# Hand-over from routing to the expert phase: tile table built on chip, pad rows split over two queues and narrowed, waits regrouped, PE kept busy

A Trainium2 kernel in raw Bass, reviewed for correctness before it was run.

## The reference

~~~python
import numpy as np
import jax
import jax.numpy as jnp
def _softmax(x, axis=-1):
    return jax.nn.softmax(x, axis=axis)
def _gelu(x):
    return jax.nn.gelu(x, approximate=True)
def _silu(x):
    return jax.nn.silu(x)
def _sigmoid(x):
    return jax.nn.sigmoid(x)
def _layernorm(x, axis=-1, eps=1e-05):
    m = jnp.mean(x, axis=axis, keepdims=True)
    v = jnp.var(x, axis=axis, keepdims=True)
    return (x - m) / jnp.sqrt(v + eps)
def _scatter_add(tgt, idx, src, axis=0):
    return tgt.at[idx].add(src)
def _segment_sum(src, seg, n):
    return jax.ops.segment_sum(src, seg, n)
kernel_name = 'mk_gps_d1_gnn_r8_a491df'
def setup_inputs(seed: int=0):
    np.random.seed(seed)
    _w = jnp.asarray
    def _rec_inputs():
        import jax
        import jax.numpy as jnp
        _gk = jax.random.key(seed)
        x = -0.0003713 + 1 * jax.random.normal(jax.random.fold_in(_gk, 1), (6250, 256), jnp.float32)
        src = jax.random.randint(jax.random.fold_in(_gk, 2), (100000,), 0, 6250, jnp.int32)
        dst = jnp.minimum((6250 * jax.random.uniform(jax.random.fold_in(_gk, 3), (100000,)) ** 2.0).astype(jnp.int32), 49999)
        _o = jnp.argsort(dst, stable=True)
        src = src[_o]
        dst = dst[_o]
        return (x, src, dst)
    x, src, dst = _rec_inputs()
    def _L0_gnn_setup():
        import jax, jax.numpy as jnp
        import numpy as np
        N_NODES = 6250
        EPS = 1e-12
        key = jax.random.key(seed)
        k1, k2, k3 = jax.random.split(key, 3)
        d_in, d_out, n_edges = (256, 256, 100000)
        input_matrix = jax.random.normal(k1, (N_NODES, d_in), dtype=jnp.float32)
        adjacency_coo_matrix = jax.random.randint(k2, (2, n_edges), 0, N_NODES, dtype=jnp.int64)
        W = jax.random.normal(k3, (2 * d_in, d_out), dtype=jnp.float32) * (1.0 / np.sqrt(2 * d_in))
        b = jnp.zeros((d_out,), dtype=jnp.float32)
        return {'input_matrix': input_matrix, 'adjacency_coo_matrix': adjacency_coo_matrix, 'W': W, 'b': b}
    _L0_gnn_all = _L0_gnn_setup()
    _L0_gnn_in = {k: v for k, v in _L0_gnn_all.items() if k in ('W', 'b')}
    del _L0_gnn_all
    def _L0_mix_setup():
        import jax, jax.numpy as jnp
        import numpy as np
        DIM = 256
        HEADS = 4
        DIM_HEAD = 32
        NUM_MEM = 4
        HIDDEN = HEADS * DIM_HEAD
        SCALE = DIM_HEAD ** (-0.5)
        def rmsnorm(x, g):
            n = jnp.linalg.norm(x, axis=-1, keepdims=True)
            return x / jnp.maximum(n, 1e-12) * g * x.shape[-1] ** 0.5
        key = jax.random.key(seed)
        ks = jax.random.split(key, 8)
        B, N = (4, 2048)
        return {'x': jax.random.normal(ks[0], (B, N, DIM), jnp.float32), 't': jax.random.normal(ks[1], (B,), jnp.float32), 'w_qkv': jax.random.normal(ks[2], (DIM, 3 * HIDDEN), jnp.float32) * 0.02, 'mem_kv': jax.random.normal(ks[3], (2, HEADS, DIM_HEAD, NUM_MEM), jnp.float32), 'w_out': jax.random.normal(ks[4], (HIDDEN, DIM), jnp.float32) * 0.02, 'b_out': jnp.zeros((DIM,), jnp.float32), 'g_out': jnp.ones((DIM,), jnp.float32), 'g_pre': jnp.ones((DIM,), jnp.float32)}
    _L0_mix_all = _L0_mix_setup()
    _L0_mix_in = {k: v for k, v in _L0_mix_all.items() if k in ('t', 'w_qkv', 'mem_kv', 'w_out', 'b_out', 'g_out', 'g_pre')}
    del _L0_mix_all
    def _L0_ffn_setup():
        import jax, jax.numpy as jnp
        import numpy as np
        TOP_K = 2
        LN_EPS = 1e-05
        key = jax.random.key(seed)
        ks = jax.random.split(key, 8)
        B, S, D, E, H = (16, 1024, 256, 8, 1024)
        x = jax.random.normal(ks[0], (B, S, D), dtype=jnp.float32)
        Wr = jax.random.normal(ks[1], (D, E), dtype=jnp.float32) * 0.1
        br = jnp.zeros((E,), dtype=jnp.float32)
        ln_g = jnp.ones((E, D), dtype=jnp.float32)
        ln_b = jnp.zeros((E, D), dtype=jnp.float32)
        W1 = jax.random.normal(ks[2], (E, D, H), dtype=jnp.float32) * (1.0 / np.sqrt(D))
        b1 = jnp.zeros((E, H), dtype=jnp.float32)
        W2 = jax.random.normal(ks[3], (E, H, D), dtype=jnp.float32) * (1.0 / np.sqrt(H))
        b2 = jnp.zeros((E, D), dtype=jnp.float32)
        return {'x': x, 'Wr': Wr, 'br': br, 'ln_g': ln_g, 'ln_b': ln_b, 'W1': W1, 'b1': b1, 'W2': W2, 'b2': b2}
    _L0_ffn_all = _L0_ffn_setup()
    _L0_ffn_in = {k: v for k, v in _L0_ffn_all.items() if k in ('Wr', 'br', 'ln_g', 'ln_b', 'W1', 'b1', 'W2', 'b2')}
    del _L0_ffn_all
    return {'x': x, 'src': src, 'dst': dst, 'L0_gnn_W': _L0_gnn_in['W'], 'L0_gnn_b': _L0_gnn_in['b'], 'L0_mix_t': _L0_mix_in['t'], 'L0_mix_w_qkv': _L0_mix_in['w_qkv'], 'L0_mix_mem_kv': _L0_mix_in['mem_kv'], 'L0_mix_w_out': _L0_mix_in['w_out'], 'L0_mix_b_out': _L0_mix_in['b_out'], 'L0_mix_g_out': _L0_mix_in['g_out'], 'L0_mix_g_pre': _L0_mix_in['g_pre'], 'L0_ffn_Wr': _L0_ffn_in['Wr'], 'L0_ffn_br': _L0_ffn_in['br'], 'L0_ffn_ln_g': _L0_ffn_in['ln_g'], 'L0_ffn_ln_b': _L0_ffn_in['ln_b'], 'L0_ffn_W1': _L0_ffn_in['W1'], 'L0_ffn_b1': _L0_ffn_in['b1'], 'L0_ffn_W2': _L0_ffn_in['W2'], 'L0_ffn_b2': _L0_ffn_in['b2']}
def reference(x, src, dst, L0_gnn_W, L0_gnn_b, L0_mix_t, L0_mix_w_qkv, L0_mix_mem_kv, L0_mix_w_out, L0_mix_b_out, L0_mix_g_out, L0_mix_g_pre, L0_ffn_Wr, L0_ffn_br, L0_ffn_ln_g, L0_ffn_ln_b, L0_ffn_W1, L0_ffn_b1, L0_ffn_W2, L0_ffn_b2):
    import jax
    import jax.numpy as jnp
    def _L0_gnn_ref(input_matrix, adjacency_coo_matrix, W, b):
        import jax, jax.numpy as jnp
        import numpy as np
        N_NODES = 6250
        EPS = 1e-12
        src = adjacency_coo_matrix[0]
        dst = adjacency_coo_matrix[1]
        neigh_sum = jax.ops.segment_sum(input_matrix[src], dst, num_segments=N_NODES)
        deg = jax.ops.segment_sum(jnp.ones_like(dst, dtype=input_matrix.dtype), dst, num_segments=N_NODES)
        neigh_mean = neigh_sum / jnp.maximum(deg, 1.0)[:, None]
        h = jnp.concatenate([input_matrix, neigh_mean], axis=-1)
        out = jax.nn.relu(h @ W + b)
        norm = jnp.maximum(jnp.linalg.norm(out, axis=-1, keepdims=True), EPS)
        return out / norm
    def _L0_mix_ref(x, t, w_qkv, mem_kv, w_out, b_out, g_out, g_pre):
        import jax, jax.numpy as jnp
        import numpy as np
        DIM = 256
        HEADS = 4
        DIM_HEAD = 32
        NUM_MEM = 4
        HIDDEN = HEADS * DIM_HEAD
        SCALE = DIM_HEAD ** (-0.5)
        def rmsnorm(x, g):
            n = jnp.linalg.norm(x, axis=-1, keepdims=True)
            return x / jnp.maximum(n, 1e-12) * g * x.shape[-1] ** 0.5
        b, n, c = x.shape
        xn = rmsnorm(x, g_pre)
        qkv = xn @ w_qkv
        q, k, v = jnp.split(qkv, 3, axis=-1)
        def to_heads(z):
            return z.reshape(b, n, HEADS, DIM_HEAD).transpose(0, 2, 3, 1)
        q, k, v = map(to_heads, (q, k, v))
        mk = jnp.broadcast_to(mem_kv[0], (b, HEADS, DIM_HEAD, NUM_MEM))
        mv = jnp.broadcast_to(mem_kv[1], (b, HEADS, DIM_HEAD, NUM_MEM))
        k = jnp.concatenate([mk, k], axis=-1)
        v = jnp.concatenate([mv, v], axis=-1)
        q = jax.nn.softmax(q, axis=-2) * SCALE
        k = jax.nn.softmax(k, axis=-1)
        context = jnp.einsum('bhdn,bhen->bhde', k, v)
        out = jnp.einsum('bhde,bhdn->bhen', context, q)
        out = out.transpose(0, 3, 1, 2).reshape(b, n, HIDDEN)
        out = rmsnorm(out @ w_out + b_out, g_out)
        return out + x
    def _L0_ffn_ref(x, Wr, br, ln_g, ln_b, W1, b1, W2, b2):
        import jax, jax.numpy as jnp
        import numpy as np
        TOP_K = 2
        LN_EPS = 1e-05
        B, S, D = x.shape
        N = B * S
        xt = x.reshape(N, D)
        logits = xt @ Wr + br
        probs = jax.nn.softmax(logits, axis=-1)
        top_p, top_idx = jax.lax.top_k(probs, TOP_K)
        weights = top_p / top_p.sum(axis=-1, keepdims=True)
        mu = xt.mean(axis=-1, keepdims=True)
        var = ((xt - mu) ** 2).mean(axis=-1, keepdims=True)
        xn = (xt - mu) * jax.lax.rsqrt(var + LN_EPS)
        xe = xn[None, :, :] * ln_g[:, None, :] + ln_b[:, None, :]
        h = jax.nn.gelu(jnp.einsum('end,edh->enh', xe, W1) + b1[:, None, :], approximate=False)
        y = jnp.einsum('enh,ehd->end', h, W2) + b2[:, None, :]
        y_tok = jnp.transpose(y, (1, 0, 2))
        sel = jnp.take_along_axis(y_tok, top_idx[:, :, None], axis=1)
        out = (weights[:, :, None] * sel).sum(axis=1)
        return out.reshape(B, S, D)
    edge_index = jnp.stack([src, dst])
    xn = _layernorm(x, axis=-1)
    x = x + _L0_gnn_ref(xn, edge_index, L0_gnn_W, L0_gnn_b) + _L0_mix_ref(xn[None], L0_mix_t, L0_mix_w_qkv, L0_mix_mem_kv, L0_mix_w_out, L0_mix_b_out, L0_mix_g_out, L0_mix_g_pre)[0]
    x = x + _L0_ffn_ref(_layernorm(x, axis=-1)[None], L0_ffn_Wr, L0_ffn_br, L0_ffn_ln_g, L0_ffn_ln_b, L0_ffn_W1, L0_ffn_b1, L0_ffn_W2, L0_ffn_b2)[0]
    return x
_drawn_inputs = setup_inputs
def setup_inputs(seed=0):
    import zlib
    import numpy as np
    out = dict(_drawn_inputs(seed))
    spreads = {'L0_gnn_b': (0.0, 0.8),
     'L0_mix_b_out': (0.0, 0.1),
     'L0_mix_g_out': (1.0, 0.2),
     'L0_mix_g_pre': (1.0, 0.6),
     'L0_ffn_br': (0.0, 0.1),
     'L0_ffn_ln_g': (1.0, 0.2),
     'L0_ffn_ln_b': (0.0, 0.344),
     'L0_ffn_b1': (0.0, 0.328),
     'L0_ffn_b2': (0.0, 0.1)}
    factors = {'L0_mix_w_qkv': 8.0, 'L0_mix_mem_kv': 8.0, 'L0_mix_w_out': 8.0}
    for name, (base, spread) in spreads.items():
        noise = np.random.default_rng([zlib.crc32(name.encode()), seed]).standard_normal(out[name].shape)
        drawn = base * np.exp(spread * noise) if base else spread * noise
        out[name] = jnp.asarray(drawn.astype(out[name].dtype))
    for name, factor in factors.items():
        out[name] = (out[name] * factor).astype(out[name].dtype)
    return out
~~~

## The kernel before

This version passed the check below.

Parts that the change does not touch are left out, as marked.

~~~python
from contextlib import ExitStack
import concourse.bass as bass
from concourse import mybir
F32 = mybir.dt.float32
BF16 = mybir.dt.bfloat16
F32R = mybir.dt.float32r
I32 = mybir.dt.int32
U32 = mybir.dt.uint32
ALU = mybir.AluOpType
ACT = mybir.ActivationFunctionType
AX = mybir.AxisListType.X
ds = bass.ds
P = 128
N = 6250
D = 256
DC = D // P
NT = (N + P - 1) // P
TAIL = N - (NT - 1) * P
EDGES = 100000
EROWS = 784
EFULL, EREST = EDGES // P, EDGES % P
EJ, EP = 7, EROWS // 7
NOWHERE = 1 << 20
STEPS_J = 7
STEP_BLOCK = 8
S_GROUP = 4
X_AHEAD = 8
LN_BUFS = 3
LN_UNITS = (NT + 1) // 2
BLOCKS = (EFULL + 1 + (NT - 1) + STEP_BLOCK - 1) // STEP_BLOCK
RT = 6
FIRST, SECOND = 3, 4
GROUP_AT = [0, FIRST] + list(range(FIRST + SECOND, NT, RT))
GROUP_LEN = [FIRST, SECOND] + [RT] * (len(GROUP_AT) - 2)
GROUPS = len(GROUP_AT)
ACCW = D + 2
HEADS, HD = 4, 32
HID = HEADS * HD
MEM = 4
SPLITS = 4
KVW = 2 * HID + 2
EXPERTS, HIDDEN = 8, 1024
HC = HIDDEN // P
MT = 2 * P
CAP = NT * P + MT
PADROW = EXPERTS * CAP
PAYW = 266
W_AT, ID_AT = D, D + EXPERTS
MOE_TILES = (2 * N + EXPERTS * (MT - 1)) // MT
MOE_PARTS = 4
OUT_ROWS = NT * P + P
EPS_LN = 1e-5
TINY = 1e-12
SCALE = HD ** -0.5
class Links:
    def __init__(self, eng, sem):
        self.eng, self.sem, self.count = eng, sem, 0
    def after(self, ins):
        self.count = self.count + 1
        ins.then_inc(self.sem, 1)
        self.eng.wait_ge(self.sem, self.count)
def until(eng, sem, value):
    if isinstance(value, int) and value <= 0:
        return
    eng.wait_ge(sem, value)
def stand_alone(eng, passed):
    eng.sem_inc(passed, 1)
def repeat(eng, links, body, first, end):
    start = links.count if links else 0
    body(first)
    if end - first <= 1:
        return
    per = (links.count - start) if links else 0
    with eng.Fori(first + 1, end) as i:
        if links:
            links.count = start + (i - first) * per if per else start
# ... lines 77 to 82 left out
def build_program(nc, x, src, dst, gnn_W, gnn_b, w_qkv, mem_kv, w_out, b_out, g_out, g_pre,
                  Wr, br, ln_g, ln_b, W1, b1, W2, b2, out):
    ctx = ExitStack()
    with ctx:
        def sb(name, shape, dt=F32):
            return ctx.enter_context(nc.sbuf_tensor(name, shape, dt))
        def shared(name, shape):
            with nc.sbuf_tensor(name + "_lent", shape, F32) as lent:
                pass
            return lent, sb(name, shape)
        def sem(name):
            return ctx.enter_context(nc.semaphore(name))
        def dram(name, shape, dt=F32):
            return nc.dram_tensor(name, shape, dt, kind="Internal").ap()
        edges_d = dram("edges_d", (EROWS, 2, P), I32)
        z_d = dram("z_d", (NT * P, D))
        xnT_d = dram("xnT_d", (NT, P, D))
        bu_d = dram("bu_d", (NT, P, 2 * D))
        kept_d = dram("kept_d", (EROWS, 2, P), I32)
        step_d = dram("step_d", (P * STEPS_J,))
        bucket_d = dram("bucket_d", (PADROW + MT, PAYW))
        w2hi_d = dram("w2hi_d", (EXPERTS, P, HC * D))
        w2lo_d = dram("w2lo_d", (EXPERTS, P, HC * D))
        moetab_d = dram("moetab_d", (2, P), I32)
        w1s = sb("w1s", [P, EXPERTS * DC * HIDDEN])
        w2s, w2s_r = shared("w2s", [P, EXPERTS * HC * D])
        taken = {"a": 0, "b": 0, "c": 0}
        LATE = EXPERTS * HC * D // 2
        def lend(stage, n):
            at = taken[stage]
            taken[stage] += n
            if stage != "a":
                assert at + n <= EXPERTS * HC * D - LATE
                return w2s[:, LATE + at:LATE + at + n]
            if at + n <= LATE:
                return w2s[:, at:at + n]
# ... lines 119 to 140 left out
        ed_flat = lend("a", EJ * 2 * P)
        ed = ed_flat.bitcast(I32).rearrange("p (j k e) -> p j k e", j=EJ, k=2)
        steps_flat = lend("a", STEPS_J * 2 * P)
        steps_e = steps_flat.bitcast(I32).rearrange("p (j k e) -> p j k e", j=STEPS_J, k=2)
# ... lines 145 to 152 left out
        G = sb("G", [P, STEP_BLOCK, ACCW])
        S, S_r = shared("S", [P, 2, S_GROUP, P])
        S_flat = S[:, :, :, :].rearrange("p a b n -> p (a b n)")
        GW = STEP_BLOCK * ACCW
# ... lines 157 to 160 left out
        BUCKETS = NT + 1
# ... lines 162 to 169 left out
        QW = HC * D // SPLITS
# ... lines 171 to 219 left out
        PART = HIDDEN // MOE_PARTS
# ... lines 221 to 253 left out
        ecol = tiny2(STEPS_J)
        ecol_i = tiny2(STEPS_J).bitcast(I32)
        dcol = tiny2(STEPS_J)
        d128 = tiny2(STEPS_J)
# ... lines 258 to 272 left out
        rnB = tiny2(1)
        small3 = [xTs[:, :], edge_tabs[:, RT * PAYW:2 * P * STEPS_J]]
        used3 = [0, 0]
        def tiny3(*shape):
            n = 1
            for k in shape:
                n *= k
            k = 0 if used3[0] + n <= D else 1
            used3[k] += n
            assert used3[k] <= (D, 2 * P * STEPS_J - RT * PAYW)[k]
            v = small3[k][:, used3[k] - n:used3[k]]
            return v.rearrange("p (a b) -> p a b", b=shape[1]) if len(shape) == 2 else v
        rn, nrm, ss6, ratio, nbias, dl, e2, w1, w2 = (tiny3(RT) for _ in range(9))
        ve, sd, rsd = (tiny3(RT, 2) for _ in range(3))
        st6, lg, mx, ix = tiny3(RT, 6), tiny3(RT, 8), tiny3(RT, 8), tiny3(RT, 8)
        mv, ixf, posf = tiny3(RT, 2), tiny3(RT, 2), tiny3(RT, 2)
        posi = [tiny3(RT, 2).bitcast(I32) for _ in range(2)]
        tile_table = tiny3(2).bitcast(I32)
        padrow = G_flat[:, RT * D:RT * D + PAYW]
        small4 = sb("small4", [P, 6 * RT * EXPERTS])
        oh1, oh2, wv, wt, rk, pp = (small4[:, k * RT * EXPERTS:(k + 1) * RT * EXPERTS].rearrange("p (t e) -> p t e", e=EXPERTS)
                                    for k in range(6))
        picked = sb("picked", [P, RT, EXPERTS], BF16)
        dcnt = sb("dcnt", [P, EXPERTS])
        bank = [ctx.enter_context(nc.psum_tensor(f"bank{i}", [P, 512], F32)) for i in range(8)]
        x_bank, z_bank = bank[0:LN_BUFS], bank[LN_BUFS:2 * LN_BUFS]
        names = """consts_pool consts_dve kv_weights_in kv_weights acc_zeroed weights_in neigh_in dve_links act_links sort_links edges_written edges_in
            unsorted_mm unsorted_ready edges_kept row_in row_hot row_rank row_pos row_out bases_mm edges_in_again
            var_ready ln_sd ln_ready xn_ready xnT_mm xnT_ready z_mm z_ready z_copied
            sd_ready rstd_ready sel_ready qu_weights
            cmp_ready counts_ready ecol_ready step_rows_out drow_in steps_in stepsf_ready stepT_ready tables_ready
            s_built p_ready acc_done waits_passed
            xa_norm xaT_mm xa_ready xa_out kv_mm kv_act kv_dve kmaxT km_ready kmaxrowT kmaxrow_ready mk_exp ek_sub ek_exp ctx_mm
            ctx_ready ctxT_mm ctxT_ready M2_mm M2_ready
            xb_in sb_in s_made qu_mm qu_evac q_sub q_exp q_ready qT_mm qT_sb o_mm o_evac o_nrm bu_ready bu_out u_out
            w1_in w2raw_in w2_split w2_out bf_mm bf_evac fold_done b1_mm late_free w2_in
            y_ready nrm_ready x1_ready ve_ready sd_done scale_ready pay_x xT_mm xT_ready
            lg_mm pick_ready e2_ready rank_mm pay_ready
            mtab_cnt mtab_ready mtab_out moetab_in zrows
            pads_out xT2_mm xs_ready xe_free w1hi_ready w1_ready h_mm h_hi h_split l2_done ys_ready y_add""".split()
        s = {n: sem(n) for n in names}
        pair = {n: [sem(f"{n}{h}") for h in range(2)] for n in (
            "u_in", "b_in", "x1_out", "scattered",
            "xe_in", "w2l_in")}
        g_in = [[sem(f"g_in{h}{k}") for k in range(STEP_BLOCK // S_GROUP)] for h in range(2)]
        x_in = [sem(f"x_in{k}") for k in range(X_AHEAD)]
        UN = 8
        z_out = [sem(f"z_out{k}") for k in range(LN_BUFS)]
        def scattered_by(g):
            return 32 * sum(GROUP_LEN[g % 2:g + 1:2])
        SCATTERED = [scattered_by(GROUPS - 1 - (GROUPS - 1 - h) % 2) for h in range(2)]
        W1_FREE = [g for g in range(GROUPS) if GROUP_AT[g] * PAYW < w1_end][-1]
        def part(it, half):
            return 2 * it + half if it else 1
# ... lines 327 to 329 left out
        out_t = out.rearrange("(t p) d -> p t d", p=P)
        def moe_tiles(eng, links, body):
            def two(turn):
                body(2 * turn, 0)
                body(2 * turn + 1, 1)
            body(-1, 1)
            repeat(eng, links, two, 0, MOE_TILES // 2 - 1)
            body(MOE_TILES - 2, 0)
            body(MOE_TILES - 1, 1)
        def in_range(i, ahead):
            return not isinstance(i, int) or 0 <= i + ahead < MOE_TILES
        def expert_of(eng, t):
            return eng.value_load(moetab[0:1, ds(P + t, 1)], min_val=0, max_val=EXPERTS - 1)
        def w1_part(e, q):
            return w1s[:, ds(e * (DC * HIDDEN), DC * HIDDEN)].rearrange("p (k n) -> p k n", n=HIDDEN)[:, :, q * PART:(q + 1) * PART]
        def tiles_of(n):
            return 2 * n, 1 if n == LN_UNITS - 1 else 2
        def z_taken(eng, n):
            if n >= 0:
                eng.wait_ge(s["z_copied"], n // 2 + 1)
            if n >= 1:
                eng.wait_ge(s["z_ready"], (n + 1) // 2)
        def z_stored(eng):
            for k in range(LN_BUFS):
                eng.wait_ge(z_out[k], 16 * ((LN_UNITS - 1 - k) // LN_BUFS + 1))
        def load_w2(eng, first, end, done):
            for e in range(first, end):
                eng.dma_start(w2s_r[:, e * HC * D:(e + 1) * HC * D].bitcast(F32R), w2hi_d[e]).then_inc(done, 16)
        def split(eng, links, hi, lo, v):
            links.after(eng.tensor_copy(hi.bitcast(F32R), v))
            return eng.tensor_tensor(lo.bitcast(F32R), v, hi, ALU.subtract)
        SPLIT_AT = EXPERTS + 1
        SPLIT_END = SPLIT_AT + EXPERTS * SPLITS
        block = ctx.enter_context(nc.Block())
        @block.sync
        def _(sp):
            def load_x(n):
                t0, nt = tiles_of(n)
                until(sp, x_in[n % X_AHEAD], 16 * (n // X_AHEAD))
                if n < LN_UNITS - 1:
                    sp.dma_start(x_all[:, t0:t0 + nt, :], x_t[:, t0:t0 + nt, :]).then_inc(x_in[n % X_AHEAD], 16)
                else:
                    sp.dma_start(x_all[0:TAIL, NT - 1, :], x[(NT - 1) * P:N, :]).then_inc(x_in[n % X_AHEAD], 16)
            for n in range(4):
# ... lines 374 to 434 left out
            def io_split(t, q):
# ... lines 436 to 442 left out
                sp.dma_start(w2raw.rearrange("p (c n) -> p c n", n=D),
                             w2_parts[ds(e, 1), q].rearrange("o p c n -> p (o c) n")).then_inc(s["w2raw_in"], 16)
            io_b(0, first=True)
            sp.wait_ge(s["M2_ready"], 1)
            for t in range(1, SPLIT_AT):
# ... lines 448 to 453 left out
            def load_ub(g):
                u, b = (v[:, 0:GROUP_LEN[g], :] for v in ub_of[g])
                t0, nt = GROUP_AT[g], GROUP_LEN[g]
                sp.dma_start(u, bu_t[:, t0:t0 + nt, D:2 * D]).then_inc(pair["u_in"][g % 2], 16)
                sp.dma_start(b, bu_t[:, t0:t0 + nt, 0:D]).then_inc(pair["b_in"][g % 2], 16)
            load_ub(0)
            load_ub(1)
            for t in range(SPLIT_END + 1, NT - 1):
                io_b(t)
            io_b(NT - 1, last=True)
            store_b(NT - 1)
            sp.wait_ge(s["u_out"], 16 * NT)
            sp.wait_ge(s["bu_out"], 16 * NT)
            load_ub(2)
            load_ub(3)
            for g in range(GROUPS):
                t0, nt = GROUP_AT[g], GROUP_LEN[g]
                sp.wait_ge(s["x1_ready"], g + 1)
                sp.dma_start(out_t[:, t0:t0 + nt, :], acc[:, t0:t0 + nt, 0:D]).then_inc(pair["x1_out"][g % 2], 16)
                if 2 <= g <= GROUPS - 3:
                    if ub_of[g + 2] is ub_acc:
                        for k in (1, 2):
                            sp.wait_ge(pair["scattered"][k % 2], scattered_by(k))
                    load_ub(g + 2)
            sp.wait_ge(s["mtab_ready"], 1)
            sp.dma_start(moetab_d.rearrange("k p -> p k"), tile_table,
                         allow_slow_non_contiguous=True).then_inc(s["mtab_out"], 16)
            for e in range(EXPERTS):
                r = sp.value_load(padpos_i[0:1, e:e + 1], min_val=0, max_val=PADROW - MT)
                sp.dma_start(bucket_d[ds(r, MT), :].rearrange("(j p) w -> p j w", p=P),
                             padrow.rearrange("p (o w) -> p o w", o=1).to_broadcast([P, 2, PAYW])).then_inc(s["pads_out"], 16)
                if e == 2:
                    sp.wait_ge(s["mtab_out"], 16)
                    sp.dma_start(moetab[0:1, :], moetab_d.rearrange("(o k) p -> o (k p)", o=1)).then_inc(s["moetab_in"], 16)
            sp.wait_ge(s["zrows"], 16 * 3)
            sp.wait_ge(s["pads_out"], 16 * EXPERTS)
            for h in range(2):
                sp.wait_ge(pair["scattered"][h], SCATTERED[h])
            sp.wait_ge(s["moetab_in"], 16)
            def load_xe(t, h, turn):
                r = sp.value_load(moetab[0:1, ds(t, 1)], min_val=0, max_val=PADROW)
                until(sp, s["xe_free"], t - 1)
                sp.dma_start(xe[h], bucket_d[ds(r, MT), :].rearrange("(j p) w -> p j w", p=P)).then_inc(pair["xe_in"][h], 16)
            def load_xes(turn):
                for h in range(2):
                    load_xe(2 * turn + h, h, turn)
            repeat(sp, None, load_xes, 0, MOE_TILES // 2)
            sp.wait_ge(s["y_add"], 16 * 2 * MOE_TILES)
        @block.gpsimd
        def _(pool):
            def iota_f(ap, pattern, base, mult):
                return pool.iota(ap, pattern=pattern, base=base, channel_multiplier=mult, allow_small_or_imprecise_dtypes=True)
            iota_f(iota[:, :], [[1, P]], 0, 0)
            iota_f(pcol, [[0, 1]], 0, 1)
# ... lines 508 to 511 left out
            iota_f(iota8, [[1, EXPERTS]], 0, 0)
            iota_f(padpos, [[CAP, EXPERTS]], 0, 1)
            iota_f(idcol, [[P, NT]], 0, 1).then_inc(s["consts_pool"], 1)
            def sort_places():
                pool.wait_ge(s["unsorted_ready"], 2)
                with pool.If(pool.value_load(flag[0:1, 0:1], min_val=0, max_val=1) > 0):
                    def place(row):
                        pool.wait_ge(s["row_pos"], row + 1)
# ... lines 520 to 546 left out
            def scatters(g):
                pool.wait_ge(s["pay_ready"], g + 1)
                stand_alone(pool, s["waits_passed"])
                for tt in range(GROUP_LEN[g]):
                    t = GROUP_AT[g] + tt
                    n = TAIL if t == NT - 1 else P
                    for c in range(2):
                        pool.indirect_dma_start(out=bucket_d[:, :],
                                                out_offset=bass.IndirectOffsetOnAxis(ap=posi[g % 2][0:n, tt, c:c + 1], axis=0),
                                                in_=acc[0:n, t, :], in_offset=None).then_inc(pair["scattered"][g % 2], 16)
            pool.wait_ge(s["late_free"], 1)
            for j in range(2):
                pool.dma_start(bucket_d[PADROW + j * P:PADROW + (j + 1) * P, :], padrow).then_inc(s["zrows"], 16)
            pool.dma_start(out[NT * P:NT * P + P, :], padrow[:, 0:D]).then_inc(s["zrows"], 16)
            pool.wait_ge(s["w2_out"], 32 * EXPERTS * SPLITS)
            w2_after = {1: (2, 3), 2: (7,), 4: (6,), 5: (4, 5), 7: (0, 1)}
# ... lines 563 to 566 left out
            def load_w2l(t, g):
                e = expert_of(pool, t)
                if not isinstance(t, int) or t > 0:
                    pool.wait_ge(s["l2_done"], MOE_PARTS * t + 2 * g - 2)
                    stand_alone(pool, s["waits_passed"])
                n = HC * D // 2
                pool.dma_start(w2l[g].bitcast(F32R), w2lo_d[ds(e, 1), :, g * n:(g + 1) * n].rearrange("o p n -> (o p) n")
                               ).then_inc(pair["w2l_in"][g], 16)
            def add_y(t, par, j):
                pool.wait_ge(s["ys_ready"], t + 1)
                until(pool, s["y_add"], 16 * (2 * t + j))
                stand_alone(pool, s["waits_passed"])
                pool.indirect_dma_start(out=out[:, :], out_offset=bass.IndirectOffsetOnAxis(ap=nid[par][:, j:j + 1], axis=0),
                                        in_=ys[par][:, j, :], in_offset=None, compute_op=ALU.add).then_inc(s["y_add"], 16)
            for h in range(2):
                pool.wait_ge(pair["scattered"][h], SCATTERED[h])
            pool.wait_ge(s["moetab_in"], 16)
            def moe(i, par):
                for g in range(2):
                    if in_range(i, -1):
                        add_y(i - 1, 1 - par, g)
                    if in_range(i, 1):
                        load_w2l(i + 1, g)
            moe_tiles(pool, None, moe)
            for g in range(2):
                add_y(MOE_TILES - 1, 1, g)
        @block.scalar
        def _(act):
            L = Links(act, s["act_links"])
# ... lines 596 to 604 left out
            act.dma_start(next_first[0:EP - 2], dst[0:last].rearrange("(p n) -> p n", n=row)[1:EP - 1, 0:1],
                          allow_slow_non_contiguous=True).then_inc(s["edges_in"], 16)
            act.dma_start(next_first[EP - 2:EP - 1], dst[last:last + 1].rearrange("(p e) -> p e", p=1)).then_inc(s["edges_in"], 16)
            def unit_sd(n):
# ... lines 609 to 785 left out
            def r_pay(g):
                t0, nt = GROUP_AT[g], GROUP_LEN[g]
                act.wait_ge(s["scale_ready"], g + 1)
                act.wait_ge(pair["x1_out"][g % 2], 16 * (g // 2 + 1))
                for tt in range(nt):
                    x1 = acc[:, t0 + tt, 0:D]
# ... lines 792 to 807 left out
                act.wait_ge(s["pick_ready"], g + 1)
                act.activation(e2[:, 0:nt], dl[:, 0:nt], ACT.Exp).then_inc(s["e2_ready"], 1)
            r_relu(0)
            for g in range(GROUPS):
                r_sd(g)
                if g + 1 < GROUPS:
                    r_relu(g + 1)
                if g:
                    r_e2(g - 1)
                r_pay(g)
                r_xT(g)
            r_e2(GROUPS - 1)
            act.wait_ge(s["moetab_in"], 16)
            act.wait_ge(s["fold_done"], 2 * EXPERTS)
            for g in (W1_FREE - 1, W1_FREE):
                act.wait_ge(pair["scattered"][g % 2], scattered_by(g))
            def first_weights(t, q, e):
                act.activation(w1hi[:, :, q * PART:(q + 1) * PART].bitcast(F32R), w1_part(e, q), ACT.Copy).then_inc(s["w1hi_ready"], 1)
            def moe(i, par):
                if in_range(i, 2):
                    e = expert_of(act, i + 2)
                if in_range(i, 1):
                    act.wait_ge(s["xs_ready"], i + 2)
                for q in range(MOE_PARTS):
                    n = MOE_PARTS * (i + 1) + q
                    if in_range(i, 1):
                        act.wait_ge(s["h_mm"], n + 1)
                        until(act, s["h_split"], n - 1)
                        for k in range(2):
                            g = act.activation(raw[q % 2][:, k * MT:(k + 1) * MT], bank[q][:, k * MT:(k + 1) * MT], ACT.Gelu,
                                               bias=b1c[1 - par][:, 2 * q + k:2 * q + k + 1])
                        g.then_inc(s["act_links"], 1)
# ... lines 840 to 843 left out
                    if in_range(i, 1):
                        act.wait_ge(s["act_links"], gelu_done)
                        until(act, s["l2_done"], n - MOE_PARTS + 1)
                        act.activation(hhi[:, q * 2 * MT:(q + 1) * 2 * MT].bitcast(F32R), raw[q % 2], ACT.Copy).then_inc(s["h_hi"], 1)
            e0 = expert_of(act, 0)
            for q in range(MOE_PARTS):
# ... lines 850 to 852 left out
        def _(dve):
            L = Links(dve, s["dve_links"])
# ... lines 855 to 873 left out
            dve.wait_ge(s["consts_pool"], 1)
            dve.tensor_scalar(ident[:, :], iota[:, :], pcol, None, ALU.is_equal).then_inc(s["consts_dve"], 1)
            dve.tensor_scalar(before[:, :], iota[:, :], pcol, None, ALU.is_gt)
            for k in range(3):
# ... lines 878 to 920 left out
            def sort_edges():
                SL = Links(dve, s["sort_links"])
# ... lines 923 to 1084 left out
            L.after(dve.tensor_tensor(km1, km1, km2, ALU.max))
            dve.tensor_copy(kmaxb, km1.to_broadcast([P, HID])).then_inc(s["km_ready"], 1)
            dve.wait_ge(s["kmaxrowT"], 1)
            L.after(dve.tensor_copy(kmaxrow, bank[6][:, 0:P]))
# ... lines 1089 to 1173 left out
            def r_y(g):
                t0, nt = GROUP_AT[g], GROUP_LEN[g]
                dve.wait_ge(pair["u_in"][g % 2], 16 * (g // 2 + 1))
                for tt in range(nt):
                    y = acc[:, t0 + tt, 0:D]
# ... lines 1179 to 1182 left out
            def r_x1(g):
                t0, nt = GROUP_AT[g], GROUP_LEN[g]
                dve.wait_ge(s["nrm_ready"], g + 1)
                dve.wait_ge(pair["b_in"][g % 2], 16 * (g // 2 + 1))
                L.after(dve.tensor_scalar(rn[:, 0:nt], nrm[:, 0:nt], TINY, None, ALU.max))
                L.after(dve.reciprocal(rn[:, 0:nt], rn[:, 0:nt]))
# ... lines 1189 to 1236 left out
            def r_place(g):
                t0, nt = GROUP_AT[g], GROUP_LEN[g]
                if g >= 2:
                    dve.wait_ge(pair["scattered"][g % 2], scattered_by(g - 2))
                dve.tensor_reduce(dcnt[:, :], picked[:, 0:nt, :].rearrange("p t e -> p e t"), AX, ALU.add)
                dve.wait_ge(s["rank_mm"], g + 1)
# ... lines 1243 to 1254 left out
                def per_row(v):
                    return v[:, 0:nt].rearrange("p (t o) -> p t o", o=1).to_broadcast([P, nt, EXPERTS])
                dve.tensor_tensor(wv[:, 0:nt, :], oh1[:, 0:nt, :], per_row(w1), ALU.mult)
                L.after(dve.tensor_tensor(wt[:, 0:nt, :], oh2[:, 0:nt, :], per_row(w2), ALU.mult))
                dve.tensor_tensor(acc[:, t0:t0 + nt, W_AT:W_AT + EXPERTS], wv[:, 0:nt, :], wt[:, 0:nt, :], ALU.add).then_inc(s["pay_ready"], 1)
                dve.wait_ge(s["pay_ready"], g + 1)
            r_y(0)
            r_y(1)
            dve.memset(picked[:, :, :], 0.0)
            L.after(dve.memset(padrow, 0.0))
            dve.tensor_scalar(padrow[:, ID_AT:ID_AT + 1], pcol, float(NT * P), None, ALU.add).then_inc(s["late_free"], 1)
            r_x1(0)
            r_scale(0)
            for g in range(1, GROUPS):
                r_x1(g)
                if g + 1 < GROUPS:
                    r_y(g + 1)
                r_pick(g - 1)
                r_scale(g)
                r_place(g - 1)
            r_pick(GROUPS - 1)
            r_place(GROUPS - 1)
            cf, ntf, ce = (rk[:, k, :] for k in range(3))
            ci, dl8, j8 = pp[:, 0, :].bitcast(I32), pp[:, 1, :], pp[:, 2, :]
            rc, ec = ss6[:, 0:1], ss6[:, 1:2]
            dve.wait_ge(s["mtab_cnt"], 1)
            L.after(dve.tensor_copy(cf, bank[5][:, 64:64 + EXPERTS]))
            dve.tensor_tensor(padpos_i, padpos, cf, ALU.add)
            L.after(dve.tensor_scalar(ci, cf, float(MT - 1), None, ALU.add))
            L.after(dve.tensor_scalar(ci, ci, 8, None, ALU.logical_shift_right))
            L.after(dve.tensor_copy(ntf, ci))
            L.after(dve.tensor_tensor_scan(ce, ones49[:, 0:EXPERTS], ntf, 0.0, ALU.mult, ALU.add))
            L.after(dve.tensor_scalar(dl8, ntf, -float(MT), float(CAP), ALU.mult, ALU.add))
            L.after(dve.scalar_tensor_tensor(out=j8, in0=ce, scalar=pcol, in1=dl8, op0=ALU.is_le, op1=ALU.mult, accum_out=rc))
            L.after(dve.scalar_tensor_tensor(out=j8, in0=ce, scalar=pcol, in1=ones49[:, 0:EXPERTS], op0=ALU.is_le, op1=ALU.mult, accum_out=ec))
            L.after(dve.scalar_tensor_tensor(out=rc, in0=pcol, scalar=float(MT), in1=rc, op0=ALU.mult, op1=ALU.add))
            dve.tensor_scalar(tile_table[:, 0:1], rc, float(PADROW), None, ALU.min)
            dve.tensor_scalar(tile_table[:, 1:2], ec, float(EXPERTS - 1), None, ALU.min).then_inc(s["mtab_ready"], 1)
            for g in (1, 2):
                dve.wait_ge(pair["scattered"][g % 2], scattered_by(g))
            L.after(dve.memset(sel[:, :, :], 0.0))
            for e in range(EXPERTS):
                a = dve.tensor_scalar(sel[0:96, e, :], pm[0:96].to_broadcast([96, P]), float(e), None, ALU.is_equal)
            a.then_inc(s["sel_ready"], 1)
            dve.wait_ge(s["moetab_in"], 16)
            dve.wait_ge(s["fold_done"], 2 * EXPERTS)
            for g in (W1_FREE - 1, W1_FREE):
                dve.wait_ge(pair["scattered"][g % 2], scattered_by(g))
            def first_weights(t, q, e):
                dve.wait_ge(s["w1hi_ready"], MOE_PARTS * t + q + 1)
                cols = slice(q * PART, (q + 1) * PART)
                dve.tensor_tensor(w1lo[:, :, cols].bitcast(F32R), w1_part(e, q), w1hi[:, :, cols], ALU.subtract).then_inc(s["w1_ready"], 1)
            def turned(t, par, e):
                dve.wait_ge(s["xT2_mm"], t + 1)
                until(dve, s["h_mm"], MOE_PARTS * (t - 1))
                L.after(dve.tensor_copy(xhi[par].bitcast(F32R), bank[4][:, :]))
                dve.tensor_copy(b1c[par], b1T[:, ds(e * HC, HC)])
                dve.tensor_tensor(xlo[par].bitcast(F32R), bank[4][:, :], xhi[par], ALU.subtract).then_inc(s["xs_ready"], 1)
            def take_rows(t, par, e):
                dve.tensor_copy(wid[par][:, :, 0:1], xe[par][:, :, ds(W_AT + e, 1)])
                dve.tensor_copy(wid[par][:, :, 1:2], xe[par][:, :, ID_AT:ID_AT + 1]).then_inc(s["xe_free"], 1)
            def weigh(t, par):
# ... lines 1317 to 1350 left out
        def _(pe):
# ... lines 1352 to 1386 left out
            pe.wait_ge(s["unsorted_ready"], 1)
            pe.matmul(bank[6][:, 0:1], ones_b[:, :], bad_b[:, 0:1], start=True, stop=True).then_inc(s["unsorted_mm"], 1)
            ln_step(LN_SORT - 1)
            pe.wait_ge(s["unsorted_ready"], 2)
            with pe.If(pe.value_load(flag[0:1, 0:1], min_val=0, max_val=1) > 0):
                pe.wait_ge(s["bases_mm"], 1)
                pe.matmul(bank[6][:, 0:BUCKETS], ones_f, hot, start=True, stop=True).then_inc(s["bases_mm"], 1)
                def rank_row(row):
                    pe.wait_ge(s["row_hot"], row + 1)
                    pe.matmul(bank[6][:, 0:BUCKETS], before_f, hot, start=True, stop=False)
                    pe.matmul(bank[6][:, 0:BUCKETS], ones_f, seen, start=False, stop=True).then_inc(s["row_rank"], 1)
                repeat(pe, None, rank_row, 0, EROWS)
            pe.wait_ge(s["cmp_ready"], 1)
# ... lines 1400 to 1411 left out
            def walk(i, half, turn, hooks={}):
                if -1 in hooks:
                    hooks[-1]()
                for k in range(STEP_BLOCK):
# ... lines 1416 to 1419 left out
                    until(pe, s["acc_done"], step - 3)
                    pe.matmul(bank[k % 4][:, 0:ACCW], S_half[half][:, k // S_GROUP, k % S_GROUP, :], G_half[half][:, k, :], start=True, stop=True).then_inc(s["p_ready"], 1)
                    if k in (3, 5, 7):
                        follow()
# ... lines 1424 to 1444 left out
            pe.wait_ge(s["kv_dve"], NT)
            pe.transpose(bank[6][:, 0:P], kmax, ident[:, :]).then_inc(s["kmaxT"], 1)
            follow()
            pe.wait_ge(s["km_ready"], 1)
            pe.transpose(bank[6][:, 0:P], kmaxb, ident[:, :]).then_inc(s["kmaxrowT"], 1)
            follow()
            pe.wait_ge(s["mk_exp"], 1)
# ... lines 1452 to 1465 left out
            pe.wait_ge(s["ctx_ready"], 1)
            pe.transpose(bank[6][:, 0:P], ctxs, ident[:, :]).then_inc(s["ctxT_mm"], 1)
            follow()
            pe.wait_ge(s["ctxT_ready"], 1)
            pe.matmul(bank[7][:, 0:D], ctxT, w_outs, start=True, stop=True).then_inc(s["M2_mm"], 1)
            follow(4)
            pe.wait_ge(s["M2_ready"], 1)
# ... lines 1473 to 1479 left out
            def turn_q(t):
                pe.wait_ge(s["q_ready"], t + 1)
                pe.transpose(bank[6][:, 0:P], q_s, ident[:, :]).then_inc(s["qT_mm"], 1)
            def mix_out(t):
                pe.wait_ge(s["qT_sb"], t + 1)
                until(pe, s["o_evac"], t)
                pe.matmul(bank[6][:, P:P + D], qT_s, M2[:, :], start=True, stop=True).then_inc(s["o_mm"], 1)
            def bfold(e, n):
                until(pe, s["bf_evac"], 2 * e + n)
# ... lines 1489 to 1514 left out
            def r_turn(g):
                t0, nt = GROUP_AT[g], GROUP_LEN[g]
                for half in range((nt + 2) // 3):
                    pe.wait_ge(s["pay_x"], part(g, half))
                    for tt in range(3 * half, min(3 * half + 3, nt)):
                        at = (tt - 3 * half) % 2 * D
                        for c in range(DC):
                            m = pe.transpose(bank[2 * half + (tt - 3 * half) // 2][:, at + c * P:at + (c + 1) * P],
                                             acc[:, t0 + tt, c * P:(c + 1) * P], ident[:, :])
                    m.then_inc(s["xT_mm"], 1)
                    follow()
# ... lines 1526 to 1535 left out
            def r_rank(g):
                pe.wait_ge(s["pick_ready"], g + 1)
                for tt in range(GROUP_LEN[g]):
                    to = bank[5][:, tt * EXPERTS:(tt + 1) * EXPERTS]
                    pe.matmul(to, before[:, :], picked[:, tt, :], start=True, stop=False)
                    for b in range(tt):
                        pe.matmul(to, ones_b[:, :], picked[:, b, :], start=False, stop=False)
                    m = pe.matmul(to, ones_b[:, :], cnt[:, :], start=False, stop=True)
                m.then_inc(s["rank_mm"], 1)
                follow()
            for g in range(GROUPS):
                if g:
                    r_rank(g - 1)
                r_turn(g)
                r_logits(g)
            r_rank(GROUPS - 1)
            pe.wait_ge(s["pay_ready"], GROUPS)
            pe.matmul(bank[5][:, 64:64 + EXPERTS], ones_b[:, :], cnt[:, :], start=True, stop=True).then_inc(s["mtab_cnt"], 1)
            pe.wait_ge(s["moetab_in"], 16)
            pe.wait_ge(s["sel_ready"], 1)
            def turn_x(t, par, turn):
                pe.wait_ge(pair["xe_in"][par], 16 * (turn + 1))
                until(pe, s["xs_ready"], t)
                for c in range(DC):
                    for j in range(2):
                        m = pe.transpose(bank[4][:, c * MT + j * P:c * MT + (j + 1) * P], xe[par][:, j, c * P:(c + 1) * P], ident[:, :])
                m.then_inc(s["xT2_mm"], 1)
            def layer1(t, par, q):
                n = MOE_PARTS * t + q
                pe.wait_ge(s["w1_ready"], n + 1)
                if q == 0:
                    pe.wait_ge(s["xs_ready"], t + 1)
                until(pe, s["h_hi"], n - MOE_PARTS + 1)
                for half in range(2):
                    c = 2 * q + half
                    to = bank[q][:, half * MT:(half + 1) * MT]
                    for k in range(DC):
                        hi, lo = (v[:, k, c * P:(c + 1) * P].bitcast(F32R) for v in (w1hi, w1lo))
                        x_hi, x_lo = (v[par][:, k * MT:(k + 1) * MT].bitcast(F32R) for v in (xhi, xlo))
                        pe.matmul(to, hi, x_hi, start=(k == 0), stop=False)
                        pe.matmul(to, hi, x_lo, start=False, stop=False)
                        m = pe.matmul(to, lo, x_hi, start=False, stop=(k == DC - 1))
                m.then_inc(s["h_mm"], 1)
            def layer2(t, par, q, e):
                n = MOE_PARTS * t + q
                to = [bank[6 + par][:, j * D:(j + 1) * D] for j in range(2)]
                if q == 0:
                    until(pe, s["ys_ready"], t - 1)
                    pe.matmul(bank[6 + par][:, :], sel[:, ds(e, 1), :].rearrange("p o n -> p (o n)"),
                              brows[:, :].rearrange("p (o d) -> p o d", o=1).to_broadcast([P, 2, D]), start=True, stop=False,
                              skip_group_check=True)
                pe.wait_ge(s["h_split"], n + 1)
                if q % 2 == 0:
                    pe.wait_ge(pair["w2l_in"][q // 2], 16 * (t + 1))
                for c in (2 * q, 2 * q + 1):
                    w_hi = w2s_r[:, ds(e * (HC * D) + c * D, D)].bitcast(F32R)
# ... lines 1592 to 1623 left out
N_WEIGHTS = 20
LN_SORT = 4
LN_WEIGHTS = 8
LN_STEPS = 13
LATE_AT = 26
_INS = ["x", "src", "dst", "L0_gnn_W", "L0_gnn_b", "L0_mix_w_qkv", "L0_mix_mem_kv", "L0_mix_w_out", "L0_mix_b_out",
        "L0_mix_g_out", "L0_mix_g_pre", "L0_ffn_Wr", "L0_ffn_br", "L0_ffn_ln_g", "L0_ffn_ln_b", "L0_ffn_W1",
        "L0_ffn_b1", "L0_ffn_W2", "L0_ffn_b2"]
def kernel(**inputs):
# ... lines 1633 to 1638 left out
    for name in _INS:
        a = _np.ascontiguousarray(inputs[name])
        arrays[f"in_{name}_dram"] = a
        args.append(nc.dram_tensor(f"in_{name}_dram", a.shape, _mybir.dt.from_np(a.dtype), kind="ExternalInput").ap())
    out = nc.dram_tensor("out_0_dram", (OUT_ROWS, D), F32, kind="ExternalOutput").ap()
# ... lines 1644 to 1647 left out
~~~

## The change

The change shortens the gap between the router and the expert loop. The tile table no longer goes through DRAM: two small fp32 matmuls against `ident` turn it into a row of PSUM, and VectorE copies that row into `moetab` as integers. The pad rows of the eight buckets are written from the SP and Activation queues, and only in their weight and id columns, as soon as `padpos_i` is ready. 56 throw-away matmuls keep TensorE busy meanwhile, and the Pool queue no longer waits for the last scatters before it fetches weights.

~~~diff
--- before.py
+++ after.py
@@ -47,8 +47,9 @@
 PAYW = 266
 W_AT, ID_AT = D, D + EXPERTS
 MOE_TILES = (2 * N + EXPERTS * (MT - 1)) // MT
 MOE_PARTS = 4
+WARM = 56
 OUT_ROWS = NT * P + P
 EPS_LN = 1e-5
 TINY = 1e-12
 SCALE = HD ** -0.5
@@ -102,9 +103,8 @@
         step_d = dram("step_d", (P * STEPS_J,))
         bucket_d = dram("bucket_d", (PADROW + MT, PAYW))
         w2hi_d = dram("w2hi_d", (EXPERTS, P, HC * D))
         w2lo_d = dram("w2lo_d", (EXPERTS, P, HC * D))
-        moetab_d = dram("moetab_d", (2, P), I32)
         w1s = sb("w1s", [P, EXPERTS * DC * HIDDEN])
         w2s, w2s_r = shared("w2s", [P, EXPERTS * HC * D])
         taken = {"a": 0, "b": 0, "c": 0}
         LATE = EXPERTS * HC * D // 2
@@ -286,9 +286,9 @@
         ve, sd, rsd = (tiny3(RT, 2) for _ in range(3))
         st6, lg, mx, ix = tiny3(RT, 6), tiny3(RT, 8), tiny3(RT, 8), tiny3(RT, 8)
         mv, ixf, posf = tiny3(RT, 2), tiny3(RT, 2), tiny3(RT, 2)
         posi = [tiny3(RT, 2).bitcast(I32) for _ in range(2)]
-        tile_table = tiny3(2).bitcast(I32)
+        tile_table = tiny3(2)
         padrow = G_flat[:, RT * D:RT * D + PAYW]
         small4 = sb("small4", [P, 6 * RT * EXPERTS])
         oh1, oh2, wv, wt, rk, pp = (small4[:, k * RT * EXPERTS:(k + 1) * RT * EXPERTS].rearrange("p (t e) -> p t e", e=EXPERTS)
                                     for k in range(6))
@@ -307,9 +307,9 @@
             xb_in sb_in s_made qu_mm qu_evac q_sub q_exp q_ready qT_mm qT_sb o_mm o_evac o_nrm bu_ready bu_out u_out
             w1_in w2raw_in w2_split w2_out bf_mm bf_evac fold_done b1_mm late_free w2_in
             y_ready nrm_ready x1_ready ve_ready sd_done scale_ready pay_x xT_mm xT_ready
             lg_mm pick_ready e2_ready rank_mm pay_ready
-            mtab_cnt mtab_ready mtab_out moetab_in zrows
+            mtab_cnt padpos_ready mtab_ready mtab_mm moetab_set zrows
             pads_out xT2_mm xs_ready xe_free w1hi_ready w1_ready h_mm h_hi h_split l2_done ys_ready y_add""".split()
         s = {n: sem(n) for n in names}
         pair = {n: [sem(f"{n}{h}") for h in range(2)] for n in (
             "u_in", "b_in", "x1_out", "scattered",
@@ -357,8 +357,12 @@
                 eng.dma_start(w2s_r[:, e * HC * D:(e + 1) * HC * D].bitcast(F32R), w2hi_d[e]).then_inc(done, 16)
         def split(eng, links, hi, lo, v):
             links.after(eng.tensor_copy(hi.bitcast(F32R), v))
             return eng.tensor_tensor(lo.bitcast(F32R), v, hi, ALU.subtract)
+        def pad_rows(eng, e):
+            r = eng.value_load(padpos_i[0:1, e:e + 1], min_val=0, max_val=PADROW - MT)
+            eng.dma_start(bucket_d[ds(r, MT), W_AT:PAYW].rearrange("(j p) w -> p j w", p=P),
+                          padrow[:, W_AT:PAYW].rearrange("p (o w) -> p o w", o=1).to_broadcast([P, 2, PAYW - W_AT])).then_inc(s["pads_out"], 16)
         SPLIT_AT = EXPERTS + 1
         SPLIT_END = SPLIT_AT + EXPERTS * SPLITS
         block = ctx.enter_context(nc.Block())
         @block.sync
@@ -474,23 +478,16 @@
                     if ub_of[g + 2] is ub_acc:
                         for k in (1, 2):
                             sp.wait_ge(pair["scattered"][k % 2], scattered_by(k))
                     load_ub(g + 2)
-            sp.wait_ge(s["mtab_ready"], 1)
-            sp.dma_start(moetab_d.rearrange("k p -> p k"), tile_table,
-                         allow_slow_non_contiguous=True).then_inc(s["mtab_out"], 16)
-            for e in range(EXPERTS):
-                r = sp.value_load(padpos_i[0:1, e:e + 1], min_val=0, max_val=PADROW - MT)
-                sp.dma_start(bucket_d[ds(r, MT), :].rearrange("(j p) w -> p j w", p=P),
-                             padrow.rearrange("p (o w) -> p o w", o=1).to_broadcast([P, 2, PAYW])).then_inc(s["pads_out"], 16)
-                if e == 2:
-                    sp.wait_ge(s["mtab_out"], 16)
-                    sp.dma_start(moetab[0:1, :], moetab_d.rearrange("(o k) p -> o (k p)", o=1)).then_inc(s["moetab_in"], 16)
+            sp.wait_ge(s["padpos_ready"], 1)
+            for e in range(0, EXPERTS, 2):
+                pad_rows(sp, e)
             sp.wait_ge(s["zrows"], 16 * 3)
             sp.wait_ge(s["pads_out"], 16 * EXPERTS)
             for h in range(2):
                 sp.wait_ge(pair["scattered"][h], SCATTERED[h])
-            sp.wait_ge(s["moetab_in"], 16)
+            sp.wait_ge(s["moetab_set"], 1)
             def load_xe(t, h, turn):
                 r = sp.value_load(moetab[0:1, ds(t, 1)], min_val=0, max_val=PADROW)
                 until(sp, s["xe_free"], t - 1)
                 sp.dma_start(xe[h], bucket_d[ds(r, MT), :].rearrange("(j p) w -> p j w", p=P)).then_inc(pair["xe_in"][h], 16)
@@ -577,11 +574,9 @@
                 until(pool, s["y_add"], 16 * (2 * t + j))
                 stand_alone(pool, s["waits_passed"])
                 pool.indirect_dma_start(out=out[:, :], out_offset=bass.IndirectOffsetOnAxis(ap=nid[par][:, j:j + 1], axis=0),
                                         in_=ys[par][:, j, :], in_offset=None, compute_op=ALU.add).then_inc(s["y_add"], 16)
-            for h in range(2):
-                pool.wait_ge(pair["scattered"][h], SCATTERED[h])
-            pool.wait_ge(s["moetab_in"], 16)
+            pool.wait_ge(s["moetab_set"], 1)
             def moe(i, par):
                 for g in range(2):
                     if in_range(i, -1):
                         add_y(i - 1, 1 - par, g)
@@ -816,9 +811,12 @@
                     r_e2(g - 1)
                 r_pay(g)
                 r_xT(g)
             r_e2(GROUPS - 1)
-            act.wait_ge(s["moetab_in"], 16)
+            act.wait_ge(s["padpos_ready"], 1)
+            for e in range(1, EXPERTS, 2):
+                pad_rows(act, e)
+            act.wait_ge(s["moetab_set"], 1)
             act.wait_ge(s["fold_done"], 2 * EXPERTS)
             for g in (W1_FREE - 1, W1_FREE):
                 act.wait_ge(pair["scattered"][g % 2], scattered_by(g))
             def first_weights(t, q, e):
@@ -1278,9 +1276,9 @@
             ci, dl8, j8 = pp[:, 0, :].bitcast(I32), pp[:, 1, :], pp[:, 2, :]
             rc, ec = ss6[:, 0:1], ss6[:, 1:2]
             dve.wait_ge(s["mtab_cnt"], 1)
             L.after(dve.tensor_copy(cf, bank[5][:, 64:64 + EXPERTS]))
-            dve.tensor_tensor(padpos_i, padpos, cf, ALU.add)
+            dve.tensor_tensor(padpos_i, padpos, cf, ALU.add).then_inc(s["padpos_ready"], 1)
             L.after(dve.tensor_scalar(ci, cf, float(MT - 1), None, ALU.add))
             L.after(dve.tensor_scalar(ci, ci, 8, None, ALU.logical_shift_right))
             L.after(dve.tensor_copy(ntf, ci))
             L.after(dve.tensor_tensor_scan(ce, ones49[:, 0:EXPERTS], ntf, 0.0, ALU.mult, ALU.add))
@@ -1289,15 +1287,18 @@
             L.after(dve.scalar_tensor_tensor(out=j8, in0=ce, scalar=pcol, in1=ones49[:, 0:EXPERTS], op0=ALU.is_le, op1=ALU.mult, accum_out=ec))
             L.after(dve.scalar_tensor_tensor(out=rc, in0=pcol, scalar=float(MT), in1=rc, op0=ALU.mult, op1=ALU.add))
             dve.tensor_scalar(tile_table[:, 0:1], rc, float(PADROW), None, ALU.min)
             dve.tensor_scalar(tile_table[:, 1:2], ec, float(EXPERTS - 1), None, ALU.min).then_inc(s["mtab_ready"], 1)
+            dve.wait_ge(s["mtab_mm"], 1)
+            dve.wait_ge(pair["scattered"][0], scattered_by(0))
+            dve.tensor_copy(moetab[0:1, :], bank[6][0:1, 0:2 * P]).then_inc(s["moetab_set"], 1)
             for g in (1, 2):
                 dve.wait_ge(pair["scattered"][g % 2], scattered_by(g))
             L.after(dve.memset(sel[:, :, :], 0.0))
             for e in range(EXPERTS):
                 a = dve.tensor_scalar(sel[0:96, e, :], pm[0:96].to_broadcast([96, P]), float(e), None, ALU.is_equal)
             a.then_inc(s["sel_ready"], 1)
-            dve.wait_ge(s["moetab_in"], 16)
+            dve.wait_ge(s["moetab_set"], 1)
             dve.wait_ge(s["fold_done"], 2 * EXPERTS)
             for g in (W1_FREE - 1, W1_FREE):
                 dve.wait_ge(pair["scattered"][g % 2], scattered_by(g))
             def first_weights(t, q, e):
@@ -1550,9 +1551,16 @@
                 r_logits(g)
             r_rank(GROUPS - 1)
             pe.wait_ge(s["pay_ready"], GROUPS)
             pe.matmul(bank[5][:, 64:64 + EXPERTS], ones_b[:, :], cnt[:, :], start=True, stop=True).then_inc(s["mtab_cnt"], 1)
-            pe.wait_ge(s["moetab_in"], 16)
+            pe.wait_ge(s["mtab_ready"], 1)
+            for k in range(2):
+                m = pe.matmul(bank[6][0:1, k * P:(k + 1) * P], tile_table[:, k:k + 1], ident[:, :], start=True, stop=True)
+            m.then_inc(s["mtab_mm"], 1)
+            for _ in range(WARM):
+                pe.matmul(bank[7][:, :], before[:, :], ones_b[:, :].rearrange("p (o n) -> p o n", o=1).to_broadcast([P, 4, P]),
+                          start=True, stop=True)
+            pe.wait_ge(s["moetab_set"], 1)
             pe.wait_ge(s["sel_ready"], 1)
             def turn_x(t, par, turn):
                 pe.wait_ge(pair["xe_in"][par], 16 * (turn + 1))
                 until(pe, s["xs_ready"], t)
~~~

## The check

The check is the build for the chip, then a run in the instruction-level simulator with its race detector on. The run must end, and the outputs must be finite and agree with the reference within bounds. The ways it can end:

A. it passes
B. a data race: two accesses to the same memory (SBUF, PSUM or DRAM) that nothing orders, a PSUM bank conflict among them
C. a semaphore race: a wait that different increments can meet, or an increment or clear that is not ordered with a wait and can change what the wait sees
D. deadlock or hang: instructions wait on each other for ever, whether the build finds the cycle, the simulator stops, or the run times out
E. NaN or inf turns up in an output or on the way
F. wrong values: finite, but they differ from the reference by more than the check allows
G. a read of memory that was never written or still holds another tile's data, or an access out of bounds
H. the build refuses the kernel: no space, an operand or instruction that the hardware rules do not allow, or a check of the builder such as low-precision accumulation
I. the chip stops the program with an error

## The review, before the run

**Pad rows (highest risk).** The old code wrote whole `padrow` rows, zeros in columns 0:256 included. `pad_rows` now writes only `W_AT:PAYW`, which is columns 256:266.

- Bucket `e` starts at `e * CAP`. Scatters fill `count_e` rows, and the pads cover the next 256.
- No other visible line writes columns 0:256 of those pad rows. `zrows` fills only `PADROW` and up, and `bucket_d` is an Internal DRAM tensor.
- `load_xe` still reads all 266 columns of 256 rows: `sp.dma_start(xe[h], bucket_d[ds(r, MT), :]...)`.
- Any expert whose count is not a multiple of 256 has a last tile with pad rows, so nearly every expert reads never-written DRAM. The simulator supplies NaN there.

Following the NaN:

- `turn_x` transposes `xe` through PE with `ident`. If the simulator evaluates this as `in.T @ identity`, 0·NaN spoils every token of the 128-row block. If it moves data unchanged, only the pad tokens' columns are NaN.
- `turned` copies it to `xhi` and subtracts to give `xlo`. Layer 1, Gelu and layer 2 keep it per token.
- The zero weight does not remove it, since 0·NaN is NaN.
- `add_y` then adds NaN to rows `NT*P + p` of `out`. Those rows lie beyond N, yet the kernel takes care to zero them first.

A finite check on the way, a full-output check or a matmul-like transpose each fails the run. Only a pass-through transpose, with no check on the way and an output cut to N rows, survives.

**Removed Pool waits.** Pool used to wait for `SCATTERED[h]` before `load_w2l(0, g)` wrote `w2l`. `moetab_set` still implies part of that.

- There are 9 groups, starting at tiles 0, 3, 7, 13, 19, 25, 31, 37 and 43.
- `r_place(8)` waited for `scattered_by(6)` and `r_place(7)` for `scattered_by(5)`, so scatters of groups 0 to 6 are ordered.
- Groups 7 and 8 may still be reading `acc` from float 37·266 = 9842 on. If `w2l` lies there, this is a race. The layout lines are not shown.
- `add_y` needs `ys_ready`, which follows `xe_in`, and SP still waits for both `SCATTERED` values first.

**Tile table.** `tile_table` is now F32.
- Each matmul has K=128, M=1, N=128 and gives out[0,n] = table[n]. Values reach at most 52224, which is exact in fp32.
- The second `start=True` in bank 6 clears bits, not data, per the Trainium skill's "PSUM — Partial Sum Buffer". Neither group accumulates onto the other.
- VectorE waits for `mtab_mm`, then converts into the integer `moetab`. Safe.
- The write over `moetab` follows `scattered_by(0)`, which `r_place` had already passed.

**Banks 6 and 7.** PE reaches them after `pay_ready` = 9 and `mtab_ready`, behind earlier VectorE and ScalarE readers. Layer 2 writes bank 6 only after `moetab_set`. The warm-up writes bank 7 and nobody reads it before layer 2 starts afresh. The 4×128 broadcast fills 512 columns, the same form as `brows`; `before` and `ones_b` are already used as bf16 operands. Safe.

**Semaphore counts.** `pads_out`: SP issues e = 0, 2, 4, 6 and ACT issues 1, 3, 5, 7, so 8·16 = 128 meets the single wait. `padpos_ready`, `mtab_ready`, `mtab_mm` and `moetab_set` each get one increment and are waited at 1.

**Deadlock.** The chain `mtab_cnt`, `mtab_ready`, `mtab_mm`, `moetab_set` alternates PE and VectorE without a cycle. ACT issues its pads after `r_e2(GROUPS - 1)` and needs nothing from SP's later waits.

**Pad addresses.** CAP = 6528 and counts are at most 6250, so 256 pad rows fit and the two queues' pads do not overlap. `padrow` is complete before `padpos_ready`.

**Least trusted place:** the `W_AT:PAYW` slice in `pad_rows`, read against the full-width `load_xe`.

Chances: A 0.22, B 0.13, C 0.02, D 0.02, E 0.44, F 0.03, G 0.11, H 0.02, I 0.01.

Forecast: E

## The result

The version produced NaN or inf.

~~~text
NonfiniteError: bucket_d has 39168 nan elements, 57.5187969924812%
~~~

## The repair

A later version passed the same check. Against the failing version:

~~~diff
--- before.py
+++ after.py
@@ -354,20 +354,20 @@
                 eng.wait_ge(z_out[k], 16 * ((LN_UNITS - 1 - k) // LN_BUFS + 1))
         def load_w2(eng, first, end, done):
             for e in range(first, end):
                 eng.dma_start(w2s_r[:, e * HC * D:(e + 1) * HC * D].bitcast(F32R), w2hi_d[e]).then_inc(done, 16)
         def split(eng, links, hi, lo, v):
             links.after(eng.tensor_copy(hi.bitcast(F32R), v))
             return eng.tensor_tensor(lo.bitcast(F32R), v, hi, ALU.subtract)
         def pad_rows(eng, e):
             r = eng.value_load(padpos_i[0:1, e:e + 1], min_val=0, max_val=PADROW - MT)
-            eng.dma_start(bucket_d[ds(r, MT), W_AT:PAYW].rearrange("(j p) w -> p j w", p=P),
-                          padrow[:, W_AT:PAYW].rearrange("p (o w) -> p o w", o=1).to_broadcast([P, 2, PAYW - W_AT])).then_inc(s["pads_out"], 16)
+            eng.dma_start(bucket_d[ds(r, MT), :].rearrange("(j p) w -> p j w", p=P),
+                          padrow.rearrange("p (o w) -> p o w", o=1).to_broadcast([P, 2, PAYW])).then_inc(s["pads_out"], 16)
         SPLIT_AT = EXPERTS + 1
         SPLIT_END = SPLIT_AT + EXPERTS * SPLITS
         block = ctx.enter_context(nc.Block())
         @block.sync
         def _(sp):
             def load_x(n):
                 t0, nt = tiles_of(n)
                 until(sp, x_in[n % X_AHEAD], 16 * (n // X_AHEAD))
                 if n < LN_UNITS - 1:
~~~

## Why

**The fault.** `pad_rows` fills only part of each pad row:

`eng.dma_start(bucket_d[ds(r, MT), W_AT:PAYW].rearrange("(j p) w -> p j w", p=P),`

`W_AT` is `D` = 256 and `PAYW` is 266, so columns 256 to 265 are written and columns 0 to 255 are not. The old code wrote all 266 columns from `padrow`. `bucket_d` is Internal DRAM, which the simulator fills with NaN until it is written. The other visible writers do not cover these rows: the scatters write only rows that hold tokens, and the two `zrows` stores into `bucket_d` write only from `PADROW` upwards.

The reader was not narrowed with the writer. `load_xe` still takes the full width:

`sp.dma_start(xe[h], bucket_d[ds(r, MT), :].rearrange("(j p) w -> p j w", p=P))`

**The arithmetic of the message.**
- One such load covers 256 × 266 = 68096 elements. 39168 / 68096 is 57.5187969924812 %, the printed figure.
- All of `bucket_d` has 52480 × 266 elements, so the percentage is not taken over the whole tensor.
- 39168 = 153 × 256. The load therefore held 103 token rows and 153 pad rows, each pad row with its 256 unwritten columns as NaN and its ten written columns finite.
- If whole pad rows were missing, the count would be a multiple of 266, and it is not.

**The order of events.** SP and Activation each wait for `padpos_ready` and issue four pad DMAs. SP then waits for `16 * EXPERTS` on `pads_out` and for all scatters, then for `moetab_set`, and enters the loads. Ordering is therefore not the problem: every pad DMA had finished, and the bytes were in none of them. The run stops at a load of an expert's partly filled tile. The message places the NaN in the source tensor `bucket_d`, so the PE transpose and everything after it play no part in the message.

**The repair.** It puts back `bucket_d[ds(r, MT), :]` as destination and the whole of `padrow`, broadcast to `[P, 2, PAYW]`, as source. `padrow` was set by `dve.memset(padrow, 0.0)` and had its id column written afterwards, so a pad row is now zero except for its id. This is a cure: the bytes that `load_xe` reads get defined values again, and no check was relaxed.

**What has nothing to do with it.** The repair changes only that one DMA. The passing version still has:
- the tile table in F32 and its two matmuls into `bank[6]`;
- the `WARM` matmuls;
- the pads split over SP and Activation;
- `padpos_ready` and `moetab_set`;
- the Pool queue without its two `SCATTERED` waits.

Narrowing the load instead would not be enough, because the token rows need columns 0 to 255.

**Not settled.** The message does not name the instruction or the loop trip. Tiles are loaded in order of expert, so the first tile with pad rows would normally be expert 0's last, but its row count is not shown. How far the NaN would have travelled is also not shown, since the run ended first.

## On a chip

Nothing shown says what unwritten Internal DRAM holds on a chip, so the harm there is not settled. By the code, pad tokens carry weight 0 and an id from `NT * P` upwards, so finite stale bytes should do no harm to the first N rows; bytes that read as NaN or inf could put NaN into the surplus rows of `out`. Whether an fp32 transpose on TensorE would spread such a value to real tokens is not shown.

## The review in hindsight

The forecast was right and named the cause. The deciding step was to set the writer's columns against the reader's: "`load_xe` still reads all 266 columns of 256 rows", together with the remark that no other visible line fills columns 0:256 of the pad rows.

One step weakened it. After finding the read of NaN, the review followed it through `turn_x`, Gelu and `add_y`, and made a pass hang on how the simulator evaluates a transpose, on whether values are checked on the way and on where `out` is cut. That left 0.22 on a pass. The failure came from the load itself, whose NaN share is exactly 153 × 256 of 256 × 266. The two slices already showed that a plain DMA would fetch undefined data, whatever came later.

The 0.13 on a race rested mainly on the removed Pool waits. The passing version keeps that removal, so the check does not object to it; the layout lines that would have closed it beforehand are left out. The findings on the table matmuls, semaphore counts, banks and pad addresses agree with the later pass.

## What to carry to other kernels

When a change narrows a write that fills padding, list every later read of those rows and compare its columns with the new slice; a zero weight does not make unread bytes out of bytes that are loaded. Ordering does not help here: a semaphore can show that a fill has finished, but not that it covered what is read. When a message gives a count and a percentage, divide them to get the size that the percentage is taken over, compare it with the accesses in the code, then test the count against their rows and columns to see which bytes fit.
